# A change to a kernel

A Trainium2 kernel in raw Bass. Each change is traced through the code before it is run; then its result is given, and at the end why.

## The inputs

From the reference program:

~~~python
kernel_name = 'mk_adj_resnorm_d4_adj_256_e5f05c'
~~~

The reference program's inputs, by name, type and shape:

~~~text
x: float32 [128, 64, 256]
adj: float32 [64, 64]
L0_gnn_W1: float32 [256, 128]
L0_gnn_b1: float32 [128]
L0_gnn_W2: float32 [128, 256]
L0_gnn_b2: float32 [256]
L1_gnn_W1: float32 [512, 256]
L1_gnn_b1: float32 [512]
L1_gnn_g1: float32 [512]
L1_gnn_be1: float32 [512]
L1_gnn_W2: float32 [256, 512]
L1_gnn_b2: float32 [256]
L1_gnn_g2: float32 [256]
L1_gnn_be2: float32 [256]
L2_gnn_W_lin: float32 [256, 256]
L2_gnn_W_val: float32 [256, 256]
L2_gnn_a: float32 [4, 64]
L2_gnn_W_out: float32 [256, 256]
L2_gnn_src: int32 [512]
L2_gnn_dst: int32 [512]
L3_gnn_Wg0: float32 [256, 256]
L3_gnn_bg0: float32 [256]
L3_gnn_Wg1: float32 [256, 256]
L3_gnn_bg1: float32 [256]
L3_gnn_Wih: float32 [4, 1024, 256]
L3_gnn_Whh: float32 [4, 1024, 256]
L3_gnn_bih: float32 [4, 1024]
L3_gnn_bhh: float32 [4, 1024]
~~~

## The kernel

This version passes the check below. Parts that the changes do not touch are left out, as marked.

~~~python
from contextlib import ExitStack, contextmanager
import concourse.bass as bass
from concourse import mybir
F32 = mybir.dt.float32
BF16 = mybir.dt.bfloat16
F16 = mybir.dt.float16
I32 = mybir.dt.int32
ALU = mybir.AluOpType
ACT = mybir.ActivationFunctionType
AX = mybir.AxisListType.X
P = 128
N = 64
D = 256
# ... lines 14 to 20 left out
class Chain:
    def __init__(self, eng, sem, entries):
        self.eng, self.sem, self.entries, self.n, self.turns = eng, sem, entries, 0, 0
    def go(self, ins):
        ins.then_inc(self.sem, 1)
        self.n += 1
    def link(self, ins):
        self.go(ins)
        self.eng.wait_ge(self.sem, self.turns + self.n)
    @contextmanager
    def loop(self, count, per_turn, start=0):
        at, outer = self.n, self.turns
        self.eng.sem_inc(self.entries, 1)
        with self.eng.Fori(start, start + count) as i:
            self.turns = outer + (i - start) * per_turn
            yield i
            assert self.n - at == per_turn, (self.n - at, per_turn)
        self.n, self.turns = at + count * per_turn, outer
TABLES = dict(eye=N, not_eye=N, below=N, first=N, from_first=N, tie=N, sub=N, sup=N, same=LEVELS * N,
# ... lines 40 to 46 left out
def constant_tables():
# ... lines 48 to 50 left out
    parts = dict(eye=p == c, not_eye=p != c, below=p > c + 1, first=p == c + 1, from_first=p > c,
# ... lines 52 to 57 left out
class Mem:
    def __init__(self, nc, ctx):
        self.nc, self.ctx = nc, ctx
        self.ps = ctx.enter_context(nc.psum_tensor("ps", [P, 8 * 512], F32))
    def sb(self, name, shape, dt=F32):
        return self.ctx.enter_context(self.nc.sbuf_tensor(name, shape, dt))
    def sem(self, name):
        return self.ctx.enter_context(self.nc.semaphore(name))
def scope(nc, ctx):
    held = []
    def sb(name, shape, dt=F32):
        return ctx.enter_context(nc.sbuf_tensor(name, shape, dt))
    def sem(name):
        held.append(ctx.enter_context(nc.semaphore(name)))
        return held[-1]
# ... lines 73 to 78 left out
    sem.clear = clear
    return sb, sem
def spectral_basis(nc, m, io):
    with ExitStack() as ctx:
        sb, sem = scope(nc, ctx)
        at, width = table_slices()
        tab = sb("tab", [N, width])
        T = {k: tab[:, a:b] for k, (a, b) in at.items()}
        eye = T["eye"]
        adj2 = sb("adj2", [N, 2, N])
        ones = sb("ones", [N, P])
# ... lines 90 to 96 stand in the diff
        heads, rhos, pick = sb("heads", [N, LEVELS]), sb("rhos", [N, LEVELS]), sb("pick", [N, LEVELS, N])
        big = [sb(f"big{i}", [N, N]) for i in range(14)]
        dup = sb("dup", [N, 2 * P])
        ps = m.ps
        tables_in = sem("tables_in")
        adj_in = sem("adj_in")
        bd_zero = sem("bd_zero")
        bd_adj_in = sem("bd_adj_in")
# ... lines 105 to 119 stand in the diff
                sp.dma_start(tab[:, :], io["tables"]).then_inc(tables_in, 16)
                sp.dma_start(adj2[:, 0, :], io["adj"]).then_inc(adj_in, 16)
                sp.dma_start(adj2[:, 1, :], io["adj_t"]).then_inc(adj_in, 16)
                sp.wait_ge(tables_in, 16)
                sp.wait_ge(adj_in, 32)
                load_weights(m, io, sp)
                sp.wait_ge(bd_zero, 1)
                for h in range(2):
                    sp.dma_start(m.bd_adj[h * N:(h + 1) * N, h * N:(h + 1) * N], io["adj_t"]).then_inc(bd_adj_in, 16)
                sp.wait_ge(bd_adj_in, 32)
            @block.gpsimd
            def _(pool):
                pool.memset(m.bd_adj[:, :], 0.0).then_inc(bd_zero, 1)
                pool.wait_ge(tables_in, 16)
                pool.wait_ge(adj_in, 32)
                load_rows(m, io, pool)
                pool.memset(m.bd_u[:, :], 0.0).then_inc(bd_zero, 1)
                pool.memset(m.bd_ut[:, :], 0.0).then_inc(bd_zero, 1)
                pool.memset(m.bd_hat[:, :], 0.0).then_inc(bd_zero, 1)
            @block.scalar
# ... lines 140 to 148 stand in the diff
                    act.wait_ge(sq2_in, l * 2 + 2)
                    act.activation(c(59), c(58), ACT.Sqrt).then_inc(sq2_out, 1)
            @block.tensor
            def _(pe):
                pe.wait_ge(tables_in, 16)
# ... lines 154 to 171 stand in the diff
                    mm = pe.matmul(ps[0:N, 512 + l:513 + l], T["same"][:, l * N:(l + 1) * N], heads[:, l:l + 1],
                                   start=True, stop=True)
                mm.then_inc(turn_out, 1)
                with pe.Fori(0, LEVELS) as l:
                    pe.wait_ge(turn_in, l * 4 + 3)
                    pe.matmul(ps[:, 512:512 + 2 * N], ones[:, :], W4[:, 0:2 * N], start=True, stop=True)\
                        .then_inc(turn_out, 1)
                    pe.wait_ge(turn_in, l * 4 + 4)
                    pe.matmul(ps[:, 1024:1024 + 3 * N], ones[:, :], W4[:, N:4 * N], start=True, stop=True)\
                        .then_inc(turn_out, 1)
                    pe.wait_ge(turn_in, l * 4 + 5)
                    pe.sem_inc(pe_turns, 1)
                    pe.matmul(ps[0:N, 0:N], big[8][:, :], eye, start=True, stop=True)
                    pe.matmul(ps[0:N, 512:512 + N], big[9][:, :], eye, start=True, stop=True).then_inc(turn_out, 1)
                    pe.wait_ge(turn_in, l * 4 + 6)
                    pe.sem_inc(pe_turns, 1)
# ... lines 188 to 190 left out
                pe.matmul(ps[0:N, 0:N], vt[:, :], eye, start=True, stop=True).then_inc(turn_out, 1)
                pe.wait_ge(turn_in, 4 * LEVELS + 4)
                pe.matmul(ps[:, 512:512 + N], dup[:, 0:P], big[0][:, :], start=True, stop=True)
                pe.matmul(ps[:, 1024:1024 + N], dup[:, P:2 * P], mat[:, N:2 * N], start=True, stop=True)\
                    .then_inc(turn_out, 1)
            @block.vector
            def _(dve):
                ch = Chain(dve, dve_step, dve_turns)
                link, go = ch.link, ch.go
                tt, ts, stt = dve.tensor_tensor, dve.tensor_scalar, dve.scalar_tensor_tensor
                A = mat[:, 0:N]
                dve.wait_ge(tables_in, 16)
                dve.wait_ge(adj_in, 32)
                link(dve.memset(ones[:, :], 1.0))
                link(dve.memset(col[:, :], 0.0))
                link(dve.tensor_reduce(c(0), adj2[:, :, :], mybir.AxisListType.XY, ALU.add))
                link(tt(big[0][:, :], adj2[:, 0, :], eye, ALU.mult))
                link(dve.tensor_reduce(c(1), big[0][:, :], AX, ALU.add))
                link(tt(c(2), c(0), c(1), ALU.subtract))
                link(ts(c(3), c(2), 1.0, None, ALU.add))
                link(dve.tensor_copy(c(0), c(2)))
                link(ts(c(1), c(2), 0.0, None, ALU.is_gt))
                ts(c(2), c(2), 1e-30, None, ALU.max).then_inc(sqrt_in, 1)
                dve.wait_ge(sqrt_out, 1)
                link(dve.reciprocal(c(4, 2), c(4, 2)))
                link(tt(c(4), c(4), c(1), ALU.mult))
                link(tt(big[1][:, :], adj2[:, 0, :], adj2[:, 1, :], ALU.add))
                link(ts(big[2][:, :], eye, c(0), None, ALU.mult))
                link(stt(big[1][:, :], big[1][:, :], -0.5, big[2][:, :], ALU.mult, ALU.add))
                link(tt(big[3][:, :], adj2[:, 0, :], eye, ALU.add))
                for h in range(2):
                    link(ts(dup[:, h * N:(h + 1) * N], big[1][:, :], c(4), None, ALU.mult))
                link(ts(dup[:, P:P + N], big[3][:, :], c(5), None, ALU.mult))
                dve.tensor_copy(dup[:, P + N:2 * P], dup[:, P:P + N]).then_inc(turn_in, 1)
# ... lines 225 to 275 stand in the diff
                link(dve.tensor_reduce(c(0), big[0][:, :], AX, ALU.add))
                link(dve.tensor_reduce(c(1), big[1][:, :], AX, ALU.add))
                link(dve.tensor_reduce(c(3), big[2][:, :], AX, ALU.add))
                link(stt(c(2), c(1), -1.0, c(1), ALU.mult, ALU.max))
                link(stt(c(3), c(3), -1.0, c(3), ALU.mult, ALU.max))
                link(tt(c(0), c(0), c(2), ALU.subtract))
                link(tt(c(0), c(0), c(3), ALU.subtract))
                link(ts(c(4), c(1), 0.0, None, ALU.is_ge))
                link(ts(c(4), c(4), 2.0, -1.0, ALU.mult, ALU.add))
                link(tt(heads[:, :], T["headcol"], c(2).broadcast_to([N, LEVELS]), ALU.mult))
                ts(signs[:, :], eye, c(4), None, ALU.mult).then_inc(turn_in, 1)
# ... lines 287 to 289 left out
                link(tt(pick[:, :, :], T["head"].rearrange("p (l n) -> p l n", n=N),
                        sgn_row[:, None, :].broadcast_to([N, LEVELS, N]), ALU.mult))
                link(tt(pick[:, :, :], T["last"].rearrange("p (l n) -> p l n", n=N), pick[:, :, :], ALU.add))
                link(dve.tensor_copy(vt[:, :], eye))
                d, rho, z, abs_z, abs_d, nd, w, zr, mass = (c(i) for i in (0, 8, 28, 29, 30, 31, 32, 33, 34))
                largest, tol, gap, top, ntop, total, hi, half, value = (c(i) for i in range(35, 44))
                neg, right, start, both, shift, mu, own, s0, s1 = (c(i) for i in range(44, 53))
                num, den, z_next, close, keep, square, root, sq2, len2 = (c(i) for i in range(53, 62))
                same, off, part, off1, pad, wts, rest, tmp, fac, inv, new, z_row, origin, tmp2 = (
                    b[:, :] for b in big[0:14])
                with ch.loop(LEVELS, LEVEL_STEPS + 9 * NEWTON) as l:
                    go(tt(W4[:, 0:N], eye, d.broadcast_to([N, N]), ALU.mult))
                    go(stt(abs_d, d, -1.0, d, ALU.mult, ALU.max))
                    go(dve.tensor_copy(rho, rhos[:, bass.ds(l, 1)]))
                    go(dve.tensor_copy(same, T["same"][:, bass.ds(l * N, N)]))
                    link(tt(tmp, pick[:, bass.ds(l, 1), :], vt[:, :], ALU.mult))
                    link(dve.tensor_reduce(z, tmp, AX, ALU.add))
                    link(stt(abs_z, z, -1.0, z, ALU.mult, ALU.max))
                    link(stt(mass, abs_z, 1.0 / ROOT2, abs_d, ALU.mult, ALU.max))
                    ts(W4[:, N:2 * N], eye, mass, None, ALU.mult).then_inc(turn_in, 1)
# ... lines 310 to 313 left out
                    go(ts(off, ps[0:N, 512:512 + N], d, None, ALU.subtract))
                    link(dve.tensor_tensor_reduce(tmp2, ps[0:N, 512 + N:512 + 2 * N], same, 1.0, 0.0,
                                                  ALU.mult, ALU.max, largest))
                    link(ts(nd, zr, ROOT2 * 2.0 ** 21, largest, ALU.mult, ALU.is_gt))
                    go(ts(W4[:, N:2 * N], eye, z, nd, ALU.mult, ALU.mult))
                    go(ts(W4[:, 2 * N:3 * N], eye, nd, None, ALU.mult))
                    link(ts(W4[:, 3 * N:4 * N], eye, w, nd, ALU.mult, ALU.mult))
                    tt(z, z, nd, ALU.mult).then_inc(turn_in, 1)
                    go(stt(tmp, off, -1.0, off, ALU.mult, ALU.max))
                    link(tt(tmp2, T["tie"], off, ALU.subtract))
                    link(stt(tmp, tmp, TIE, tmp2, ALU.is_lt, ALU.mult))
                    link(tt(off, off, tmp, ALU.add))
# ... lines 326 to 333 left out
                    link(ts(tmp, off1, 0.0, BIG, ALU.is_le, ALU.mult))
                    go(ts(tol, largest, 8 * 2.0 ** -24, None, ALU.mult))
                    link(dve.tensor_tensor_reduce(tmp2, off1, tmp, 1.0, BIG, ALU.add, ALU.min, gap))
                    go(ts(ntop, gap, BIG / 2, None, ALU.is_le))
                    link(ts(top, gap, BIG / 2, None, ALU.is_gt))
                    link(tt(total, total, top, ALU.mult))
                    link(stt(hi, gap, ntop, total, ALU.mult, ALU.add))
                    link(ts(half, hi, 0.5, None, ALU.mult))
                    link(ts(tmp, off, half, None, ALU.subtract))
                    link(dve.reciprocal(tmp2, tmp))
                    link(dve.tensor_tensor_reduce(tmp, tmp2, wts, 1.0, 0.0, ALU.mult, ALU.add, value))
# ... lines 345 to 348 left out
                    link(stt(start, right, -2.0, both, ALU.mult, ALU.add))
                    go(stt(mu, start, 1.0, half, ALU.add, ALU.mult))
                    link(ts(origin, off, shift, None, ALU.subtract))
                    link(stt(tmp, origin, 0.0, part, ALU.is_equal, ALU.mult))
                    link(dve.tensor_tensor_reduce(tmp2, wts, tmp, 1.0, 0.0, ALU.mult, ALU.add, own))
                    link(tt(rest, wts, tmp2, ALU.subtract))
                    def newton_step():
                        link(ts(tmp, origin, mu, None, ALU.subtract))
                        link(dve.reciprocal(tmp2, tmp))
                        link(stt(fac, tmp2, 1.0, rest, ALU.mult, ALU.mult, accum_out=s0))
                        link(stt(tmp, fac, 1.0, tmp2, ALU.mult, ALU.mult, accum_out=s1))
                        link(tt(s1, s1, mu, ALU.mult))
                        go(stt(num, s1, mu, own, ALU.mult, ALU.add))
                        link(stt(den, s0, 1.0, s1, ALU.add, ALU.add))
                        link(dve.reciprocal(den, den))
                        link(tt(mu, num, den, ALU.mult))
                    with ch.loop(NEWTON // NEWTON_IN_TURN, 9 * NEWTON_IN_TURN) as _:
# ... lines 366 to 368 left out
                    link(ts(tmp, origin, mu, None, ALU.subtract))
                    go(tt(rest, T["not_eye"], off, ALU.mult))
                    link(ts(tmp2, tmp, 0.0, 1e-20, ALU.is_equal, ALU.mult))
                    go(ts(part, part, nd, None, ALU.mult))
                    link(tt(rest, rest, eye, ALU.subtract))
                    link(tt(tmp, tmp, tmp2, ALU.add))
                    go(dve.reciprocal(inv, tmp))
                    go(ts(tmp2, part, -1.0, 1.0, ALU.mult, ALU.add))
                    link(dve.reciprocal(wts, rest))
                    link(tt(fac, wts, tmp, ALU.mult))
# ... lines 379 to 382 left out
                    go(ts(rest, eye, keep, None, ALU.mult))
# ... lines 384 to 403 left out
                    ts(square, square, 1e-30, None, ALU.max).then_inc(sq2_in, 1)
# ... lines 405 to 407 left out
                    stt(new, tmp, sq2, rest, ALU.mult, ALU.add).then_inc(turn_in, 1)
# ... lines 409 to 415 left out
                dve.tensor_copy(dup[:, 0:N], mat[:, N:2 * N]).then_inc(turn_in, 1)
# ... lines 417 to 430 left out
ROWS = TILES * P
# ... lines 432 to 439 left out
def row_statistics(nc, ch, m, stat, first_tile, tiles):
    ch.eng.sem_inc(ch.entries, 1)
    for t in range(tiles):
        nc.vector.bn_stats(stat[:, t, 0:6], m.X[:, bass.ds(first_tile + t, 1), :]).then_inc(ch.sem, 1)
    ch.n += tiles
    ch.eng.wait_ge(ch.sem, ch.turns + ch.n)
    ch.eng.sem_inc(ch.entries, 1)
# ... lines 447 to 451 left out
def rows_added(nc, m, ch, stat, turned, added, add):
    dve = ch.eng
    def put_together(s):
        dve.wait_ge(ch.sem, ch.turns + ch.n)
        dve.sem_inc(ch.entries, 1)
# ... lines 457 to 461 left out
    def group(g, s, previous):
        dve.wait_ge(turned, g + 1)
        add(m.X[:, bass.ds(g * G, G), :], s).then_inc(added, 1)
# ... lines 465 to 467 left out
        dve.sem_inc(ch.entries, 1)
# ... lines 469 to 472 left out
    dve.sem_inc(added, 2)
# ... lines 474 to 480 left out
def normalise(nc, m, first_tile, tiles):
    for t in range(tiles):
        u = first_tile + t
        x = m.X[:, bass.ds(u, 1), :]
        ins = nc.scalar.activation(x, x, ACT.Identity, bias=m.norm_shift[:, bass.ds(u, 1)],
                                   scale=m.norm_scale[:, bass.ds(u, 1)])
    return ins
def layer_norm(nc, m, tag, out=None):
    with ExitStack() as ctx:
        sb, sem = scope(nc, ctx)
# ... lines 491 to 495 left out
        with nc.Block() as block:
            @block.vector
            def _(dve):
# ... lines 499 to 505 left out
                if out is not None:
                    with dve.Fori(0, TILES // 2) as i:
                        x = m.X[:, bass.ds(i * 2, 1), :]
                        nc.vector.tensor_scalar(x, x, m.mv[:, bass.ds(i * 2, 1), 0], inv[:, bass.ds(i * 2, 1)],
                                                ALU.subtract, ALU.mult).then_inc(even_done, 1)
            @block.scalar
            def _(act):
                act.wait_ge(var_in, 1)
                nc.scalar.activation(root[:, :], var[:, :], ACT.Sqrt).then_inc(root_out, 1)
# ... lines 515 to 518 left out
            if out is not None:
                @block.sync
                def _(sp):
                    view = out.rearrange("(t p) d -> p t d", p=P)
                    with sp.Fori(0, TILES // 8) as i:
                        sp.wait_ge(even_done, i * 4 + 4)
                        sp.wait_ge(odd_done, i * 4 + 4)
                        sp.dma_start(view[:, bass.ds(i * 8, 8), :], m.X[:, bass.ds(i * 8, 8), :]).then_inc(stored, 16)
# ... lines 527 to 537 left out
class WeightSplit:
# ... lines 539 to 573 left out
    def slice_extremes(self, dve, n, s, carrier):
        dve.wait_ge(self.raw_in, (n + 1) * 16)
        dve.sem_inc(carrier, 1)
        dve.tensor_reduce(self.extreme[:, 0, bass.ds(n, 1)], self.slot(s), AX, ALU.max)
        dve.tensor_reduce(self.extreme[:, 1, bass.ds(n, 1)], self.slot(s), AX, ALU.min).then_inc(self.raw_used, 1)
# ... lines 579 to 584 left out
    def find_scale(self, dve, link):
# ... lines 586 to 588 left out
        dve.reciprocal(self.m.split_scale[:, :], self.largest[:, 1:2]).then_inc(self.scale_in, 1)
    def split(self, pool):
        pool.wait_ge(self.scale_in, 1)
        for n in range(SPLITS * 2):
# ... lines 593 to 600 left out
            pool.tensor_tensor(low, raw, high, ALU.subtract).then_inc(self.halves_in, 1)
            pool.wait_ge(self.halves_in, n + 1)
            pool.sem_inc(self.raw_used, 1)
# ... lines 604 to 608 left out
def two_products(nc, m, tag, first):
    ps, w = m.ps, m.weights
# ... lines 611 to 617 left out
    with ExitStack() as ctx:
        sb, sem = scope(nc, ctx)
# ... lines 620 to 626 left out
        ones = sb(f"{tag}_ones", [P, P])
# ... lines 628 to 630 left out
        ones_in, sums_out, sums_in = sem(f"{tag}_ones_in"), sem(f"{tag}_sums_out"), sem(f"{tag}_sums_in")
        step, turns = sem(f"{tag}_step"), sem(f"{tag}_turns")
        with nc.Block() as block:
            @block.gpsimd
            def _(pool):
# ... lines 636 to 639 left out
                with pool.Fori(1, GROUPS) as i:
# ... lines 641 to 643 left out
                    pool.tensor_copy(xs[:, :, :], m.X[:, bass.ds(i * G, G), :]).then_inc(xs_in, 1)
            @block.tensor
            def _(pe):
                pe.wait_ge(m.weights_in, m.weights_total)
                if not first:
                    pe.wait_ge(ones_in, 1)
                    pe.matmul(D_PS[:, 0:P], ones[:, :], m.bd_adj[:, :], start=True, stop=True).then_inc(sums_out, 1)
# ... lines 651 to 695 left out
            def _(act):
                act.wait_ge(m.weights_in, m.weights_total)
                if not first:
                    act.sem_inc(d_used, 1)
# ... lines 700 to 735 left out
            def _(dve):
                ch = Chain(dve, step, turns)
                if first:
                    dve.sem_inc(d_used, 1)
                else:
                    nc.vector.memset(ones[:, :], 1.0).then_inc(ones_in, 1)
                    dve.wait_ge(sums_out, 1)
# ... lines 743 to 753 left out
                def bias_2(i):
                    dve.wait_ge(c_out, i + 1)
                    nc.vector.tensor_tensor(mid[:, :, :], C_PS.rearrange("p (t d) -> p t d", t=G),
                                            b2[:, None, :].broadcast_to([P, G, D]), ALU.add).then_inc(mid_in, 1)
# ... lines 758 to 776 left out
def batch_normed(nc, m, io):
    ps, w, T = m.ps, m.weights, m.T
    HC = 4
# ... lines 780 to 782 left out
    with ExitStack() as ctx:
        sb, sem = scope(nc, ctx)
# ... lines 785 to 791 left out
        var, root, inv, corr, scale, mean, shift = (sb(f"l1_{k}", [P, HC + 2]) for k in
# ... lines 793 to 796 left out
        nrm_in, turned, added = (sem(f"l1_{k}") for k in ("nrm_in", "turned", "added"))
# ... lines 798 to 801 left out
        with nc.Block() as block:
            @block.gpsimd
            def _(pool):
                pool.wait_ge(normed, 1)
                pool.tensor_copy(xs[:, :, :], m.X[:, 0:G, :]).then_inc(xs_in, 1)
                with pool.Fori(1, GROUPS) as i:
                    pool.wait_ge(a_out, i)
                    pool.wait_ge(normed, i + 1)
                    pool.tensor_copy(xs[:, :, :], m.X[:, bass.ds(i * G, G), :]).then_inc(xs_in, 1)
# ... lines 811 to 815 left out
            def _(pe):
# ... lines 817 to 854 left out
                with pe.Fori(0, GROUPS // 2) as i:
                    for s in range(2):
# ... lines 857 to 862 left out
                        mm.then_inc(turned, 1)
            @block.scalar
            def _(act):
# ... lines 866 to 877 left out
                nc.scalar.activation(root[:, 0:HC], var[:, 0:HC], ACT.Sqrt).then_inc(root_out, 1)
                act.wait_ge(scales_in, 1)
                with act.Fori(0, GROUPS) as i:
                    for h in range(HC):
                        act.wait_ge(b2_out, i * HC + h + 1)
                        nc.scalar.activation(hid[:, h, :], B_PS[:, h * GR:(h + 1) * GR], ACT.Relu,
                                             bias=shift[:, h:h + 1], scale=scale[:, h:h + 1]).then_inc(hid_in, 1)
                act.wait_ge(var_in, 2)
                nc.scalar.activation(root[:, HC:], var[:, HC:], ACT.Sqrt).then_inc(root_out, 1)
# ... lines 887 to 894 left out
                with act.Fori(1, GROUPS // 2) as i:
                    for s in range(2):
                        act.wait_ge(turned, i * 2 + s - 1)
                        norm_out(i * 2 + s, s)
            @block.vector
            def _(dve):
# ... lines 901 to 904 left out
                dve.sem_inc(stats_in, HC)
                with dve.Fori(0, GROUPS // 2) as i2:
                    for s in range(2):
                        i = i2 * 2 + s
                        for h in range(HC):
                            dve.wait_ge(b_out, i * HC + h + 1)
                            dve.sem_inc(turns, 1)
# ... lines 912 to 930 left out
                dve.sem_inc(out_in, 1)
                with dve.Fori(0, GROUPS) as i:
                    dve.wait_ge(c_out, i + 1)
                    dve.sem_inc(turns, 1)
# ... lines 935 to 951 left out
def graph_attention(nc, m, io):
    ps, w = m.ps, m.weights
    def bank(k, n=1):
        return ps[:, k * 512:(k + n) * 512]
    with ExitStack() as ctx:
        sb, sem = scope(nc, ctx)
# ... lines 958 to 965 left out
        ones = sb("l2_ones", [P, P], BF16)
# ... lines 967 to 985 left out
        xs_in, turned, xt_in, q_out, v_out, xq_in, v_in, ws_in, gather_out, sum_in, leaky_in, score_out = (
            sem(f"l2_{k}") for k in ("xs_in", "turned", "xt_in", "q_out", "v_out", "xq_in", "v_in", "ws_in",
                                     "gather_out", "sum_in", "leaky_in", "score_out"))
        parts_in, dense_out, dense_in, less_max, exp_in, attn_in, turned2, w_in = (
            sem(f"l2_{k}") for k in ("parts_in", "dense_out", "dense_in", "less_max", "exp_in",
# ... lines 991 to 993 left out
        step, turns, pe_turns, pool_turns, normed = (
            sem(f"l2_{k}") for k in ("step", "turns", "pe_turns", "pool_turns", "normed"))
        nodes_in = sem("l2_nodes_in")
        def pair_edges(eng, e):
            eng.tensor_tensor(pairs[:, e, :].rearrange("p (n m) -> p n m", m=N),
                              at_node[:, 0, e, :, None].broadcast_to([P, N, N]),
                              at_node[:, 1, e, None, :].broadcast_to([P, N, N]), ALU.mult).then_inc(pairs_in, 1)
        with nc.Block() as block:
            @block.sync
            def _(sp):
                sp.dma_start(ends_i[:, :, :], io["edge_ends"]).then_inc(edges_in, 16)
                sp.dma_start(rows_i[:, :, :], io["edge_rows"]).then_inc(edges_in, 16)
                sp.dma_start(log_a[:, :], io["adj_row"].broadcast_to([P, N * N])).then_inc(adj_in, 16)
            @block.gpsimd
            def _(pool):
                pool.wait_ge(nodes_in, 1)
                pair_edges(pool, EC - 1)
                with pool.Fori(0, BLOCKS) as q:
                    with pool.Fori(0, BT) as t:
                        pool.wait_ge(turned, q * BT + t + 1)
                        pool.wait_ge(normed, q * BT + t + 1)
                        pool.tensor_copy(xs[:, :], m.X[:, bass.ds(q * BT + t, 1), :]).then_inc(xs_in, 1)
                    for k in range(CHUNKS):
                        pool.wait_ge(den_in, q * CHUNKS + k + 1)
                        pool.sem_inc(pool_turns, 1)
# ... lines 1019 to 1022 left out
                    pool.sem_inc(pool_turns, 1)
                    with pool.Fori(0, BT // 2) as i:
                        for s in range(2):
                            pool.wait_ge(y_out, q * BT + i * 2 + s + 1)
                            pool.tensor_copy(vs[s], value[:, bass.ds(i * 2 + s, 1), :]).then_inc(staged, 1)
            @block.tensor
            def _(pe):
                pe.sem_inc(turned, 1)
                pe.sem_inc(y_out, 2)
# ... lines 1032 to 1039 left out
                with pe.Fori(0, BLOCKS) as q:
                    def turn(t):
                        u = q * BT + t
                        pe.wait_ge(xs_in, u + 1)
                        pe.wait_ge(v_in, u + 1)
                        for c in range(2):
                            mm = pe.transpose(bank(0)[:, c * P:(c + 1) * P], xs[:, c * P:(c + 1) * P], w["eye"])
                        mm.then_inc(turned, 1)
# ... lines 1048 to 1092 left out
                    def turn_weights(k):
# ... lines 1094 to 1096 left out
                        pe.sem_inc(pe_turns, 1)
# ... lines 1098 to 1101 left out
                    pe.wait_ge(v_in, (q + 1) * BT + 1)
                    pe.wait_ge(parts_in, q + 1)
# ... lines 1104 to 1137 left out
            def _(act):
                act.sem_inc(v_in, 1)
                act.sem_inc(yt_in, 4)
                act.sem_inc(w_kept, 2)
                act.wait_ge(count_in, 1)
                nc.scalar.activation(log_a[:, :], log_a[:, :], ACT.Ln).then_inc(log_in, 1)
                with act.Fori(0, BLOCKS) as q:
                    def keep_turned_x(t):
                        act.wait_ge(turned, q * BT + t + 2)
                        nc.scalar.copy(xt[:, :, :], bank(0)[:, 0:D].rearrange("p (c r) -> p c r", c=2)).then_inc(xt_in, 1)
                    def keep_values(t):
                        act.wait_ge(v_out, q * BT + t + 1)
                        nc.scalar.copy(value[:, bass.ds(t, 1), :], bank(0)[:, None, D:2 * D]).then_inc(v_in, 1)
# ... lines 1151 to 1172 left out
                    def keep(k):
# ... lines 1174 to 1181 left out
                        act.sem_inc(w_kept, 1)
# ... lines 1183 to 1187 left out
                    def stage_weights(t, s):
                        act.wait_ge(y_out, q * BT + t + 1)
                        for b in range(2):
                            nc.scalar.activation(ws[s][:, :, b, :], attn[:, bass.ds(t, 1), :, :], ACT.Copy,
                                                 scale=of_batch[:, b:b + 1]).then_inc(ws_in, 1)
                    def keep_sums_turned(t, s):
                        act.wait_ge(y_out, q * BT + t + 3)
                        for h in range(2):
                            half = slice(h * N, (h + 1) * N)
                            src = bank(2 * s)[half, :].rearrange("p (c h r) -> p c h r", c=2, h=2)
                            nc.scalar.copy(yt[s][half, :, :], src[:, :, h, :]).then_inc(yt_in, 1)
# ... lines 1199 to 1208 left out
            def _(dve):
                ch = Chain(dve, step, turns)
                link = ch.link
                tt, ts, stt = nc.vector.tensor_tensor, nc.vector.tensor_scalar, nc.vector.scalar_tensor_tensor
                dve.sem_inc(dense_in, 2)
                dve.sem_inc(turned2, 2)
                dve.sem_inc(added, 2)
                nc.vector.memset(ones[:, :], 1.0).then_inc(ones_in, 1)
# ... lines 1217 to 1222 left out
                dve.sem_inc(nodes_in, 1)
# ... lines 1224 to 1239 left out
                stt(log_a[:, :], ps[:, :], 1.0, log_a[:, :], ALU.max, ALU.mult).then_inc(count_in, 1)
# ... lines 1241 to 1246 left out
                with ch.loop(BLOCKS, EC + 4 + CHUNKS * (soften + finish) + BT * (tile_steps + query_steps)) as q:
# ... lines 1248 to 1259 left out
                    dve.sem_inc(turns, 1)
# ... lines 1261 to 1269 left out
                    nc.vector.tensor_copy(part[2][:, :, :], score[:, :, :]).then_inc(parts_in, 1)
                    def less_maximum(k):
# ... lines 1272 to 1282 left out
                        tt(x, x, top[:, :, None].broadcast_to([P, NODES, N]), ALU.subtract).then_inc(less_max, 1)
                        dve.wait_ge(less_max, v + 1)
                    def normalise(k):
# ... lines 1286 to 1292 left out
                        nc.vector.reciprocal(den, den).then_inc(den_in, 1)
# ... lines 1294 to 1314 left out
def skip_lstms(nc, m, io):
    ps, T = m.ps, m.T
    with ExitStack() as ctx:
        sb, sem = scope(nc, ctx)
        wx = [sb(f"wx{s}", [P, 8 * D]) for s in range(2)]
        wh = sb("wh", [P, 8 * D])
        scale = sb("lstm_scale", [P, 2])
# ... lines 1322 to 1358 left out
        with nc.Block() as block:
# ... lines 1360 to 1377 left out
            def _(pe):
                for p in range(1, SKIPS + 1):
# ... lines 1380 to 1388 left out
                    def from_rows(i, t, c, order):
                        nodes = slice(t, t + (nw - 1) * p + 1, p)
                        for q in order:
                            bank, col = gate_bank(c, q), q * D + c * P
# ... lines 1393 to 1402 left out
                    def from_state(t, c, order, last):
                        for q in order:
                            col = q * D + c * P
# ... lines 1406 to 1425 left out
            def _(act):
                act.sem_inc(gates_free, 2)
                act.wait_ge(bias_sum, 1)
                for p in range(1, SKIPS + 1):
                    nb, nw, C, n = shape(p)
                    with act.Fori(0, n) as i:
                        for t, c, order, u, g in each_unit(p):
                            unit = units[p - 1] + i * (2 * p) + u
                            act.wait_ge(state_in_primed, unit + 1)
                            for j, q in enumerate(order):
                                act.wait_ge(gates_out, gates[p - 1] + i * (8 * p - 2) + g + j + 1)
                                ins = nc.scalar.activation(
# ... lines 1438 to 1440 left out
                                    scale=scale[:, min(p, 2) - 1:min(p, 2)])
                                ins.then_inc(gates_in, 1)
                            act.wait_ge(gates_in, gates[p - 1] + i * (8 * p - 2) + g + len(order))
                            act.sem_inc(gates_free, 1)
# ... lines 1445 to 1447 left out
            def _(dve):
                tt = nc.vector.tensor_tensor
                dve.wait_ge(bias_in, 32)
                dve.sem_inc(state_in_primed, 2)
# ... lines 1452 to 1456 left out
                for p in range(1, SKIPS + 1):
                    nb, nw, C, n = shape(p)
                    with ch.loop(n // alternate(p), (4 * (p - 1) + 4 * p) * alternate(p)) as turn:
                        for s, (t, c, order, u, g) in [(s, x) for s in range(alternate(p)) for x in each_unit(p)]:
# ... lines 1461 to 1479 left out
                            tt(low, h, high, ALU.subtract).then_inc(state_in, 1)
                            dve.wait_ge(state_in, unit + 1)
                            dve.sem_inc(state_in_primed, 1)
            @block.gpsimd
            def _(pool):
                pool.sem_inc(kept, 2)
                for p in range(1, SKIPS + 1):
                    nb, nw, C, n = shape(p)
                    def keep(i, slot):
                        pool.wait_ge(state_in, units[p - 1] + (i + 1) * (2 * p))
                        pool.sem_inc(pool_turns, 1)
# ... lines 1491 to 1503 left out
def turn_and_add(nc, m):
    ps, T = m.ps, m.T
    O_PS = [ps[:, 0:1024], ps[:, 1024:2048]]
    with ExitStack() as ctx:
        sb, sem = scope(nc, ctx)
        fixed = [sb(f"turn_fixed{s}", [P, 2, GR]) for s in range(2)]
        stat = sb("turn_stat", [P, 2, G, 8])
        fixed_in, turned, added, step, turns, pool_turns = (
            sem(f"turn_{k}") for k in ("fixed_in", "turned", "added", "step", "turns", "pool_turns"))
        with nc.Block() as block:
            @block.gpsimd
            def _(pool):
# ... lines 1516 to 1524 left out
                with pool.Fori(1, GROUPS // 2) as i:
                    for s in range(2):
                        pool.wait_ge(turned, i * 2 + s - 1)
                        pool.sem_inc(pool_turns, 1)
                        join(i * 2 + s, s)
            @block.tensor
            def _(pe):
                with pe.Fori(0, GROUPS // 2) as i:
                    for s in range(2):
# ... lines 1534 to 1539 left out
                        mm.then_inc(turned, 1)
# ... lines 1541 to 1547 left out
def program(nc, io, out):
    with ExitStack() as ctx:
# ... lines 1550 to 1564 left out
        with ExitStack() as inner:
            m.T = inner.enter_context(nc.sbuf_tensor("T1", [P, 2, ROWS], F32))
# ... lines 1567 to 1570 left out
        with ExitStack() as inner:
            m.T = inner.enter_context(nc.sbuf_tensor("T3", [P, 2, ROWS], F32))
# ... lines 1573 to 1580 left out
def kernel(**inputs):
# ... lines 1582 to 1623 left out
    io["largest"] = nc.dram_tensor("largest", (P, 1), F32, kind="Internal").ap()
# ... lines 1625 to 1627 left out
~~~

## The check

Each version is built for the chip and then run in the instruction-level simulator with its race detector on. The run must end, and the outputs must be finite and agree with the reference within bounds. A version can fail by a data race, a semaphore race, a deadlock, NaN or inf, wrong values, a read of memory that it has not written, or a refusal by the build. The simulator fills memory that was never written with NaN and refuses most reads of bytes that still belong to an earlier tile.

## Change 1, to the kernel above

~~~diff
--- before.py
+++ after.py
@@ -90,7 +90,11 @@
         mat = sb("mat", [N, 3 * N])
         signs = sb("signs", [N, N])
         col = sb("col", [N, 64])
-        row = sb("row", [1, 6 * N])
+        row_half, row_u, row_q, row_tmp = (sb(f"row_{k}", [1, N]) for k in ("half", "u", "q", "tmp"))
+        row_scaled = [sb(f"row_scaled{s}", [1, N]) for s in range(2)]
+        row_dot = sb("row_dot", [1, 1])
+        vecs = sb("vecs", [N, N - 2])
+        tails = sb("tails", [N, N - 2, 2])
         vt = sb("vt", [N, N])
         sgn_row = sb("sgn_row", [N, N])
         W4 = sb("W4", [N, 4 * N])
@@ -105,15 +109,19 @@
         dve_step = sem("eig_dve_step")
         sqrt_in, sqrt_out = sem("sqrt_in"), sem("sqrt_out")
         turn_in, turn_out = sem("turn_in"), sem("turn_out")
-        parts_in, square_out, sums_out = sem("parts_in"), sem("square_out"), sem("sums_out")
-        v_in, prods_out = sem("v_in"), sem("prods_out")
-        rows_in, update_out = sem("rows_in"), sem("update_out")
+        tail_in, square_out, pair_out, x_row_out, half_in = (
+            sem(k) for k in ("tail_in", "square_out", "pair_out", "x_row_out", "half_in"))
+        v_in, a_in, a_v_out, minus_in = sem("v_in"), sem("a_in"), sem("a_v_out"), sem("minus_in")
+        scaled_in, rows_in, update_out = sem("scaled_in"), sem("rows_in"), sem("update_out")
+        q_v_out, q_row_in, q_update_out, q_in = (sem(k) for k in ("q_v_out", "q_row_in", "q_update_out", "q_in"))
         sq2_in, sq2_out = sem("sq2_in"), sem("sq2_out")
         pe_turns = sem("pe_turns")
         dve_turns = sem("dve_turns")
         reflectors = N - 2
         def c(i, w=1):
             return col[:, i:i + w]
+        def turned(k):
+            return slice(0, N) if k % 2 == 0 else slice(2 * N, 3 * N)
         with nc.Block() as block:
             @block.sync
             def _(sp):
@@ -140,9 +148,16 @@
             def _(act):
                 act.wait_ge(sqrt_in, 1)
                 act.activation(c(4, 2), c(2, 2), ACT.Sqrt).then_inc(sqrt_out, 1)
-                with act.Fori(0, reflectors) as k:
+                for k in range(reflectors):
                     act.wait_ge(square_out, k + 1)
-                    act.activation(c(7), ps[0:N, 1536:1537], ACT.Sqrt).then_inc(sqrt_out, 1)
+                    act.activation(c(7), ps[0:N, 0:1], ACT.Sqrt).then_inc(sqrt_out, 1)
+                    act.wait_ge(x_row_out, k + 1)
+                    act.activation(row_half[:, :], ps[0:1, 512:512 + N], ACT.Copy, scale=0.5).then_inc(half_in, 1)
+                    act.wait_ge(minus_in, k + 1)
+                    act.activation(row_scaled[k % 2][:, :], row_half[:, :], ACT.Copy, scale=col[0:1, 24:25])\
+                        .then_inc(scaled_in, 1)
+                    act.wait_ge(q_v_out, k + 1)
+                    act.activation(row_q[:, :], ps[0:1, 1536:1536 + N], ACT.Copy).then_inc(q_row_in, 1)
                 with act.Fori(0, LEVELS) as l:
                     act.wait_ge(sq2_in, l * 2 + 1)
                     act.activation(c(59), c(58), ACT.Sqrt).then_inc(sq2_out, 1)
@@ -154,18 +169,32 @@
                 pe.wait_ge(turn_in, 1)
                 pe.matmul(ps[:, 0:N], dup[:, 0:P], eye, start=True, stop=True)
                 pe.matmul(ps[:, 512:512 + N], dup[:, P:2 * P], eye, start=True, stop=True).then_inc(turn_out, 1)
-                with pe.Fori(0, reflectors) as k:
-                    pe.wait_ge(parts_in, k + 1)
-                    pe.matmul(ps[:, 1536:1537], ones[:, :], c(10), start=True, stop=True).then_inc(square_out, 1)
-                    pe.matmul(ps[:, 0:2], ones[:, :], c(11, 2), start=True, stop=True).then_inc(sums_out, 1)
+                def q_update(k):
+                    pe.wait_ge(q_row_in, k + 1)
+                    pe.matmul(ps[0:N, 2560:2560 + N], row_scaled[k % 2][:, :], row_q[:, :], start=True, stop=True)\
+                        .then_inc(q_update_out, 1)
+                for k in range(reflectors):
+                    pe.wait_ge(tail_in, k + 1)
+                    pe.matmul(ps[0:N, 0:1], tails[:, k, 0:1].broadcast_to([N, N]), tails[:, k, 0:1], start=True, stop=True)\
+                        .then_inc(square_out, 1)
+                    pe.matmul(ps[0:N, 3072:3074], tails[:, k, 0:1].broadcast_to([N, N]), tails[:, k, :],
+                              start=True, stop=True).then_inc(pair_out, 1)
+                    pe.matmul(ps[0:1, 512:512 + N], tails[:, k, 0:1], eye, start=True, stop=True).then_inc(x_row_out, 1)
+                    if k:
+                        q_update(k - 1)
+                    pe.wait_ge(a_in, k + 1)
                     pe.wait_ge(v_in, k + 1)
-                    pe.sem_inc(pe_turns, 1)
-                    pe.matmul(ps[0:1, 512:512 + 3 * N], c(13), mat[:, :], start=True, stop=True).then_inc(prods_out, 1)
+                    pe.matmul(ps[0:1, 1024:1024 + N], vecs[:, k:k + 1], mat[:, turned(k)], start=True, stop=True)\
+                        .then_inc(a_v_out, 1)
+                    pe.wait_ge(scaled_in, k + 1)
                     pe.wait_ge(rows_in, k + 1)
-                    pe.sem_inc(pe_turns, 1)
-                    pe.matmul(ps[0:N, 1024:1024 + 2 * N], row[:, 0:N], row[:, N:3 * N], start=True, stop=False)
-                    pe.matmul(ps[0:N, 1024:1024 + N], row[:, N:2 * N], row[:, 0:N], start=False, stop=True)\
+                    pe.matmul(ps[0:N, 2048:2048 + N], row_scaled[k % 2][:, :], row_u[:, :], start=True, stop=False)
+                    pe.matmul(ps[0:N, 2048:2048 + N], row_u[:, :], row_scaled[k % 2][:, :], start=False, stop=True)\
                         .then_inc(update_out, 1)
+                    pe.wait_ge(q_in, k + 1)
+                    pe.matmul(ps[0:1, 1536:1536 + N], vecs[:, k:k + 1], mat[:, N:2 * N], start=True, stop=True)\
+                        .then_inc(q_v_out, 1)
+                q_update(reflectors - 1)
                 pe.wait_ge(turn_in, 2)
                 pe.matmul(ps[0:N, 0:N], ones[:, 0:N], signs[:, :], start=True, stop=True)
                 for l in range(LEVELS):
@@ -225,51 +254,59 @@
                 dve.wait_ge(turn_out, 1)
                 link(ts(A, ps[0:N, 0:N], c(4), None, ALU.mult))
                 link(dve.tensor_copy(mat[:, N:2 * N], eye))
-                link(dve.tensor_copy(mat[:, 2 * N:3 * N], eye))
                 dve.wait_ge(bd_zero, 4)
                 link(ts(m.bd_hat[0:N, 0:N], ps[0:N, 512:512 + N], c(5), None, ALU.mult))
                 link(dve.tensor_copy(m.root_deg2[0:N, :], c(5)))
                 link(dve.tensor_copy(m.root_deg2[N:P, :], c(5)))
                 link(ts(m.bd_hat[N:P, N:P], ps[N:P, 512:512 + N], m.root_deg2[N:P, :], None, ALU.mult))
-                alpha, below_sq = ps[0:N, 0:1], ps[0:N, 1:2]
-                x, v, tau, some, none, sign = c(9), c(13), c(14), c(16), c(17), c(18)
-                size, length, diff, inv_beta, inv_diff, factor = c(19), c(20), c(21), c(22), c(23), c(24)
-                row_v, row_w, row_q, row_p = (row[:, i * N:(i + 1) * N] for i in range(4))
+                square, alpha = ps[0:N, 3072:3073], ps[0:N, 3073:3074]
+                half_sign, some, least, signed, size, gamma, inverse, minus = (c(i) for i in range(17, 25))
+                link(dve.tensor_copy(tails[:, :, 1], T["first"][:, 0:reflectors]))
                 def reflect(k):
-                    below, first = T["below"][:, bass.ds(k, 1)], T["first"][:, bass.ds(k, 1)]
-                    from_first = T["from_first"][:, bass.ds(k, 1)]
-                    a_k = A[:, bass.ds(k, 1)]
-                    stt(c(10), a_k, from_first, a_k, ALU.mult, ALU.mult)
-                    tt(c(11), a_k, first, ALU.mult)
-                    stt(c(12), a_k, below, a_k, ALU.mult, ALU.mult).then_inc(parts_in, 1)
-                    go(tt(x, a_k, below, ALU.mult))
-                    dve.wait_ge(sums_out, k + 1)
-                    go(ts(some, below_sq, 0.0, None, ALU.is_gt))
-                    go(ts(none, below_sq, 0.0, None, ALU.is_le))
-                    go(ts(sign, alpha, 0.0, 2.0, ALU.is_ge, ALU.mult))
-                    link(ts(size, alpha, -1.0, None, ALU.mult))
-                    go(ts(sign, sign, -1.0, None, ALU.add))
-                    go(tt(size, size, alpha, ALU.max))
+                    e_k, mask = T["first"][:, k:k + 1], T["from_first"][:, k:k + 1]
+                    update = ps[0:N, 2048:2048 + N]
+                    if k == 0:
+                        tt(tails[:, k, 0:1], A[:, k:k + 1], mask, ALU.mult).then_inc(tail_in, 1)
+                        dve.sem_inc(a_in, 1)
+                    else:
+                        dve.wait_ge(update_out, k)
+                        before = mat[:, turned(k - 1)]
+                        stt(tails[:, k, 0:1], update[:, k:k + 1], before[:, k:k + 1], mask, ALU.add, ALU.mult)\
+                            .then_inc(tail_in, 1)
+                        tt(mat[:, turned(k)], before, update, ALU.add).then_inc(a_in, 1)
+                    dve.wait_ge(pair_out, k + 1)
+                    link(ts(half_sign, alpha, 0.0, -0.5, ALU.is_ge, ALU.add))
+                    go(ts(signed, e_k, half_sign, 2.0, ALU.mult, ALU.mult))
+                    go(ts(size, alpha, half_sign, 2.0, ALU.mult, ALU.mult))
+                    go(ts(least, square, 1e-30, None, ALU.max))
+                    link(ts(some, square, 1e-28, None, ALU.is_gt))
                     dve.wait_ge(sqrt_out, k + 2)
-                    link(tt(length, c(7), none, ALU.add))
-                    link(stt(diff, length, size, sign, ALU.add, ALU.mult))
-                    link(nc.vector.reciprocal(c(22, 2), c(20, 2)))
-                    stt(v, x, inv_diff, first, ALU.mult, ALU.add).then_inc(v_in, 1)
-                    link(stt(tau, inv_beta, sign, diff, ALU.mult, ALU.mult))
-                    link(tt(tau, tau, some, ALU.mult))
-                    link(ts(factor, tau, tau, -0.5, ALU.mult, ALU.mult))
-                    dve.wait_ge(prods_out, k + 1)
-                    link(dve.tensor_copy(row_v, ps[0:1, 512 + 2 * N:512 + 3 * N]))
-                    go(ts(row_p, ps[0:1, 512:512 + N], tau[0:1, :], None, ALU.mult))
-                    go(ts(row_q, ps[0:1, 512 + N:512 + 2 * N], tau[0:1, :], None, ALU.mult))
-                    link(dve.tensor_tensor_reduce(row[:, 4 * N:5 * N], ps[0:1, 512:512 + N], row_v, factor[0:1, :],
-                                                  0.0, ALU.mult, ALU.add, row[:, 5 * N:5 * N + 1]))
-                    stt(row_w, row_v, row[:, 5 * N:5 * N + 1], row_p, ALU.mult, ALU.add).then_inc(rows_in, 1)
-                    dve.wait_ge(update_out, k + 1)
-                    link(tt(mat[:, 0:2 * N], mat[:, 0:2 * N], ps[0:N, 1024:1024 + 2 * N], ALU.subtract))
-                with ch.loop(reflectors // 2, 2 * 18) as i:
-                    reflect(i * 2)
-                    reflect(i * 2 + 1)
+                    stt(vecs[:, k:k + 1], signed, c(7), tails[:, k, 0:1], ALU.mult, ALU.add).then_inc(v_in, 1)
+                    link(stt(gamma, size, c(7), least, ALU.mult, ALU.add))
+                    link(dve.reciprocal(inverse, gamma))
+                    dve.wait_ge(half_in, k + 1)
+                    link(stt(row_half[:, k + 1:k + 2], half_sign[0:1, :], col[0:1, 7:8], row_half[:, k + 1:k + 2],
+                             ALU.mult, ALU.add))
+                    ts(minus, inverse, some, -2.0, ALU.mult, ALU.mult).then_inc(minus_in, 1)
+                    dve.wait_ge(minus_in, k + 1)
+                    dve.wait_ge(a_v_out, k + 1)
+                    link(dve.tensor_tensor_reduce(row_tmp[:, :], ps[0:1, 1024:1024 + N], row_half[:, :], minus[0:1, :],
+                                                  0.0, ALU.mult, ALU.add, row_dot[:, :]))
+                    stt(row_u[:, :], row_half[:, :], row_dot[:, :], ps[0:1, 1024:1024 + N], ALU.mult, ALU.add)\
+                        .then_inc(rows_in, 1)
+                    q_done(k - 1)
+                def q_done(k):
+                    if k < 0:
+                        dve.sem_inc(q_in, 1)
+                        return
+                    dve.wait_ge(q_update_out, k + 1)
+                    tt(mat[:, N:2 * N], mat[:, N:2 * N], ps[0:N, 2560:2560 + N], ALU.add).then_inc(q_in, 1)
+                for k in range(reflectors):
+                    reflect(k)
+                dve.wait_ge(update_out, reflectors)
+                link(tt(A, mat[:, turned(reflectors - 1)], ps[0:N, 2048:2048 + N], ALU.add))
+                q_done(reflectors - 1)
+                dve.wait_ge(q_in, reflectors + 1)
                 link(tt(big[0][:, :], A, eye, ALU.mult))
                 link(tt(big[1][:, :], A, T["sub"], ALU.mult))
                 link(tt(big[2][:, :], A, T["sup"], ALU.mult))
~~~

### Trace

1. Hunks in order.
 - Buffers: `row` goes. `row_half, row_u, row_q, row_tmp`, two `row_scaled`, `row_dot`, `vecs` [64,62] and `tails` [64,62,2] arrive, under 1 KiB per partition net.
 - Semaphores: seven replaced by sixteen. `turned(k)` alternates columns 0:64 and 128:192 of `mat`.
 - Scalar: unrolled; four activations per k reading banks 0, 1 and 3.
 - Tensor: unrolled; square in bank 0, pair in bank 6, x row in bank 1, q update in bank 5, vA in bank 2, A update in bank 4, vQ in bank 3.
 - Vector: the eye copy into `mat[:, 2N:3N]` goes; `reflect` is rewritten and unrolled, and `q_done` arrives.

2. Does k=0 start? DVE multiplies column 0 of A (linked earlier), `tail_in`=1, then `sem_inc(a_in, 1)`. A is already complete, so the early increment promises nothing false. PE does square, pair and x row, skips `q_update`, then waits `a_in`≥1 and `v_in`≥1. ACT sets `sqrt_out` to 2, since the earlier sqrt gave 1; DVE waits for `k + 2` = 2. `half_in`=1, `minus_in`=1, `scaled_in`=1, `a_v_out`=1, `rows_in`=1, `update_out`=1. `q_done(-1)` makes `q_in`=1, so q_v(0) runs, ACT copies `row_q`, `q_row_in`=1.

3. Does a middle trip block, say k=5? DVE needs `update_out`≥5, incremented in PE's trip 4 before its `q_in` wait. PE finishes trip 4 with q_v(4), needing `q_in`≥5: one from the start plus `q_done(0..3)`, the last in `reflect(4)`. In trip 5 PE waits `q_row_in`≥5, given by ACT after q_v(4). `q_done(4)` in `reflect(5)` waits `q_update_out`≥5, issued before a_v(5). ACT reaches sqrt(5) only after q_v(4), already possible. No cycle appears.

4. Last trip: `turned(61)` is 128:192. After the loop `update_out`≥62 is reached, and A is written into 0:64, last read by a_v(60). `q_update(61)` follows q_v(61) and ACT's copy; `q_done(61)` waits 62, and `q_in` ends at 1+62=63, matching `reflectors + 1`. The old chained loop ended with an asserted step count; the new nine chained steps per reflection are ordinary trace-time increments of `ch.n`, so later absolute waits agree.

5. Could `row_half` be touched by two engines at once? ACT writes it and raises `half_in`; DVE waits, alters element k+1 through `link`, then produces `minus`. ACT waits `minus_in`, so it sees the altered row. DVE's two later uses only read. ACT's next write needs `x_row_out` k+2, hence `tail_in` k+2, hence `update_out` k+1, hence `rows_in`. Ordered.

6. `row_scaled[k % 2]` at k overwrites what q_update(k-2) read. `reflect(k-1)` waited `q_update_out`≥k-1 before `minus_in` k+1 could rise. `row_q` at k overwrites what q_update(k-1) read: PE issued that before q_v(k), and the Trainium skill, on TensorE, states that matmuls complete in program order. DVE also waits for `q_update_out` k before the `q_in` that releases q_v(k). `row_u` is reused only after `update_out`; `minus` after `scaled_in` led to `update_out`.

7. DVE's own read-after-write needs a wait. `half_sign`, `some`, `gamma`, `inverse`, the row change and the dot are linked; `signed`, `size` and `least` are covered by the link on `some`, whose count includes them. `tails[:, k, 0]` is read for `vecs` after `pair_out`, which follows PE's `tail_in` wait. `before` at k+1 was written under `a_in`; PE waited for that before a_v(k), and DVE waited `a_v_out`. Q's previous sum is ordered through `q_in`, q_v, `q_row_in`, q_update and `q_update_out`. `c(7)` is rewritten only after vecs (PE's `v_in` wait) and the two linked readers.

8. PSUM collisions by bank.
 - Bank 0 is written again only after sqrt's increment passed through DVE.
 - Bank 1: ACT's read precedes `half_in`, DVE's initial read is linked before `tail_in`.
 - Bank 2: DVE's reads end at `rows_in`.
 - Bank 3: `q_row_in` precedes the next q_v.
 - Bank 4: PE's `a_in` wait covers the addition, and `tail_in` the column read.
 - Bank 5: `q_in` precedes q_v(k), which precedes q_update(k).
 - Bank 6: reads close at the link on `some`.
 Concurrent engines are in distinct banks. The bank 4 pair uses start then accumulate over the same 64 by 64 output with no other group in that bank, as the skill's PSUM accumulation rules require.

9. First reads: `mat[:, 2N:3N]` is first written by the k=1 addition, read afterwards as `turned(1)`. `tails[:, :, 1]` is filled and linked before `tail_in`. `row_half` and `row_scaled` are written whole. Whether left-out lines use `row` cannot be told.

10. Legality: pointer scalars and row operands sit on partition 0 together; each DVE instruction has at most one PSUM tensor. `minus` is column 24 of the range 17 to 24, matching `col[0:1, 24:25]`. Copy with a pointer scale appears already in `stage_weights`. The stationary operand with step 0 is new: `tails[:, k, 0:1].broadcast_to([N, N])`. Later dims are step and count as written, partitions come from dim 0 with an ordinary row step, and fp32 does not use the fast weight load; nothing printed forbids it. `square` is rebound later in the same function, after every call of `reflect`.

11. Arithmetic: `half_sign` is ±0.5, v = x + s·|x|·e, gamma = |alpha||x| + |x|² = v·v/2. `row_half` becomes v/2, `minus` is -2/gamma, so `row_scaled` is -v/gamma. The dot is -vAv/gamma, and u = Av - v·vAv/(2 gamma). The two outer products give -(v uᵀ + u vᵀ)/gamma, added: the reflected A. Q gains -v(vᵀQ)/gamma, matching the removed subtraction. With x=0, `least` is 1e-30, its reciprocal is finite, and `some` = 0 yields zero. A column with only alpha nonzero now gets a sign flip, still a similarity, and Q carries it.

12. Forecast: no fault found. The riskiest access is `row_half` shared by ACT and DVE, closed by `act.wait_ge(minus_in, k + 1)` after the linked update. Remaining doubt lies in the step-0 stationary operand and unseen uses of `row`. The version should pass.

Verdict before the run: it passes the check (chance of passing: 84 in 100).

### Result

The version passed the check. It also gave the right result on a Trainium2 chip.

## Why change 1 passed

A near version failed with a data race:

~~~text
PsumBankConflict: PSUM bank conflict (core 0): Activation READ(ps) and the earlier DVE READ(ps) both use PSUM bank 0, partitions 0-31, and nothing orders them: the earlier instruction is DVE instruction #30 and engine Activation is only synchronized with DVE instructions through #29.
Prior Instruction I-1588 : DVE TensorScalarPtr wait:S[pair_out]>=1 out=[dt.float32@col_set+17:[[64, 64], [1, 1]]] in=[dt.float32@ps_set+1:[[4096, 64], [1, 1]], 0, -0.5] op0=AluOpType.is_ge reverse0=False op1=AluOpType.add reverse1=False apply_transpose=False is_tensor_scalar_addr=False is_scalar_tensor_tensor=False is_tensor_tensor_scan=False negate_second_output=False  update:S[eig_dve_step]++1
[cut]
~~~

From that version to this one (the hunks that bear on the fault; 5 others are left out):

~~~diff
--- before.py
+++ after.py
@@ -110,5 +110,6 @@
         sqrt_in, sqrt_out = sem("sqrt_in"), sem("sqrt_out")
         turn_in, turn_out = sem("turn_in"), sem("turn_out")
-        tail_in, pair_out, x_row_out, half_in = sem("tail_in"), sem("pair_out"), sem("x_row_out"), sem("half_in")
+        tail_in, square_out, pair_out, x_row_out, half_in = (
+            sem(k) for k in ("tail_in", "square_out", "pair_out", "x_row_out", "half_in"))
         v_in, a_in, a_v_out, minus_in = sem("v_in"), sem("a_in"), sem("a_v_out"), sem("minus_in")
         scaled_in, rows_in, update_out = sem("scaled_in"), sem("rows_in"), sem("update_out")
@@ -147,5 +150,5 @@
                 act.activation(c(4, 2), c(2, 2), ACT.Sqrt).then_inc(sqrt_out, 1)
                 for k in range(reflectors):
-                    act.wait_ge(pair_out, k + 1)
+                    act.wait_ge(square_out, k + 1)
                     act.activation(c(7), ps[0:N, 0:1], ACT.Sqrt).then_inc(sqrt_out, 1)
                     act.wait_ge(x_row_out, k + 1)
@@ -173,6 +176,8 @@
                 for k in range(reflectors):
                     pe.wait_ge(tail_in, k + 1)
-                    pe.matmul(ps[0:N, 0:2], tails[:, k, 0:1].broadcast_to([N, N]), tails[:, k, :], start=True, stop=True)\
-                        .then_inc(pair_out, 1)
+                    pe.matmul(ps[0:N, 0:1], tails[:, k, 0:1].broadcast_to([N, N]), tails[:, k, 0:1], start=True, stop=True)\
+                        .then_inc(square_out, 1)
+                    pe.matmul(ps[0:N, 3072:3074], tails[:, k, 0:1].broadcast_to([N, N]), tails[:, k, :],
+                              start=True, stop=True).then_inc(pair_out, 1)
                     pe.matmul(ps[0:1, 512:512 + N], tails[:, k, 0:1], eye, start=True, stop=True).then_inc(x_row_out, 1)
                     if k:
@@ -256,5 +260,5 @@
                 link(dve.tensor_copy(m.root_deg2[N:P, :], c(5)))
                 link(ts(m.bd_hat[N:P, N:P], ps[N:P, 512:512 + N], m.root_deg2[N:P, :], None, ALU.mult))
-                square, alpha = ps[0:N, 0:1], ps[0:N, 1:2]
+                square, alpha = ps[0:N, 3072:3073], ps[0:N, 3073:3074]
                 half_sign, some, least, signed, size, gamma, inverse, minus = (c(i) for i in range(17, 25))
                 link(dve.tensor_copy(tails[:, :, 1], T["first"][:, 0:reflectors]))
~~~

The place where the near version broke was the pair of scalars that two engines need at once: ScalarE takes the square root of `square` while VectorE reads `alpha` and `square`. In the near version one matmul put both into `ps[0:N, 0:2]`, bank 0. `pair_out` released both readers, and nothing ordered `act.activation(c(7), ps[0:N, 0:1], ACT.Sqrt)` against `ts(half_sign, alpha, ...)`. The message names that pair: the Activation read against DVE #30, which waits `S[pair_out]>=1` and reads `ps` at offset 1.

Here the square is computed twice. ScalarE waits `square_out` and reads bank 0. VectorE waits `pair_out` and reads `ps[0:N, 3072:3073]` and `ps[0:N, 3073:3074]`, bank 6. They may still overlap, but in different banks.

The rule stands in the message and in the Trainium skill's PSUM page: two engines may not use one bank and quadrant at once, two reads included. The kernel before the change also kept the two apart: `ps[:, 1536:1537]` for the root, bank 3, and `ps[:, 0:2]` for VectorE, bank 0. PE's rewrite of bank 0 is held back through `sqrt_out`, VectorE and the next `tail_in`.

The trace in hindsight. The forecast was right. Step 8 decided it: it puts the root's read in bank 0, VectorE's in bank 6, and closes both, though it never says that two unordered reads would collide.

Step 4, "last read by a_v(60)", is false: in `reflect(61)`, `before = mat[:, turned(k - 1)]` is columns 0:64, so VectorE's `stt` and `tt` read them later. The finding stands, since the final write is on VectorE after its `update_out` wait for 62, and PE had to receive those two instructions' `tail_in` and `a_in` first.

Recounts hold: sixteen semaphores, nine chained steps, `q_in` 63. Step 10 rested on no printed rule against the step-0 stationary operand, and step 9 left unseen uses of `row` open; the simulator and chip results settle both for this kernel.

To carry over. When one PSUM result feeds both ScalarE and VectorE, check that their reads are ordered or lie in different banks (or quadrants), because two unordered reads of one bank and quadrant conflict even at different columns.
